# A change to a kernel

A Trainium2 kernel in raw Bass. Each change is traced through the code before it is run; then its result is given, and at the end why.

## The inputs

The reference program's inputs, by name, type and shape:

~~~text
x: float32 [8, 256, 1024]
itok_B_2_6: int32 [8]
itok_B_1_7: int32 [8]
L0_cond_W_gate: float32 [2752, 1024]
L0_cond_W_up: float32 [2752, 1024]
L0_cond_W_down: float32 [1024, 2752]
L0_cond_A_gate: float32 [1, 16, 16, 1024]
L0_cond_B_gate: float32 [1, 16, 2752, 16]
L0_cond_A_up: float32 [1, 16, 16, 1024]
L0_cond_B_up: float32 [1, 16, 2752, 16]
L0_cond_A_down: float32 [1, 16, 16, 2752]
L0_cond_B_down: float32 [1, 16, 1024, 16]
L1_cond_weight: float32 [1024, 1024]
L1_cond_bias: float32 [1024]
L1_cond_lora_a_weights: float32 [8, 16, 1024]
L1_cond_lora_b_weights: float32 [8, 1024, 16]
L1_cond_scaling_factors: float32 [8]
~~~

## The kernel

This version passes the check below. Parts that the changes do not touch are left out, as marked.

~~~python
from contextlib import ExitStack
import concourse.bass as bass
from concourse import mybir
F32 = mybir.dt.float32
F32R = mybir.dt.float32r
ACT = mybir.ActivationFunctionType
ALU = mybir.AluOpType
P = 128
Q = 32
# ... lines 10 to 15 stand in the diff
        self.before, self.body, self.turns = before, body, turns
        self.total = before + turns * body + after
    def at(self, h, s, n):
        if s is BEFORE:
            return h * self.total + n
        if s is AFTER:
            return h * self.total + (self.before + self.turns * self.body + n)
        return h * self.total + s * self.body + (self.before + n)
def build(nc, x, l0_index, l1_index, w_gate, w_up, w_down, a_gate, b_gate, a_up, b_up, a_down, b_down,
          w_out, bias_in, a_out, b_out, scale_in, out):
    NB, NS, H = x.shape
    F = w_gate.shape[0]
    R = a_gate.shape[2]
    HALVES = 2
    BH = NB // HALVES
    T = BH * NS
    TT = 512
    NT = T // TT
    KT = H // P
    HQ = H // NQ
    FB = 256
    TURNS = F // FB - 1
    MR = F % FB // NQ * NQ // 2
    QR = MR // Q
    ADDS = KT + 1
    assert (NS, TT, 2 * R, F % FB, F // FB) == (256, 2 * NS, Q, 2 * MR, 10) and MR == 96
    assert l0_index.shape[0] == NB and NT == 2 and KT == 8
    tokens = x.rearrange("b s h -> (b s) h")
    out_tokens = out.rearrange("b s h -> (b s) h")
    with ExitStack() as ctx:
        def sbuf(name, shape, dtype=F32):
            return ctx.enter_context(nc.sbuf_tensor(name, shape, dtype))
        def sem(name):
            return ctx.enter_context(nc.semaphore(name))
        X = sbuf("X", [P, 2, KT, T], F32R)
        acc = sbuf("acc", [P, ADDS, T])
        act = sbuf("act", [P, 2, 2, T], F32R)
        Wd = sbuf("Wd", [P, 2, 2, KT, P], F32R)
        Wk = [sbuf(f"Wk{j}", [P, 2, KT, P], F32R) for j in range(2)]
        raw = [sbuf(f"raw{j}", [P, 1024]) for j in range(RAW)]
# ... lines 56 to 62 stand in the diff
        stage = [sbuf(f"stage{j}", [P, 16, 64]) for j in range(2)]
        bias = sbuf("bias", [P, KT])
# ... lines 65 to 68 left out
        ps = [ctx.enter_context(nc.psum_tensor(f"ps{j}", [P, T], F32)) for j in range(4)]
        raw_full = [sem(f"raw_full{j}") for j in range(RAW)]
        turned_full = [sem(f"turned_full{j}") for j in range(TURNED)]
        hi_full = [sem(f"hi_full{j}") for j in range(TURNED)]
        lo_full = [sem(f"lo_full{j}") for j in range(TURNED)]
        wk_used = [[sem(f"wk_used{j}{g}") for g in range(2)] for j in range(2)]
        ad_loaded, ad_turned, ad_hi, ad_full = (sem(n) for n in ("ad_loaded", "ad_turned", "ad_hi", "ad_full"))
        unit_done = [[sem(f"unit_done{w}{c}") for c in range(2)] for w in range(2)]
        silu_done = [sem(f"silu_done{c}") for c in range(2)]
        mult_done = [sem(f"mult_done{c}") for c in range(2)]
        act_hi = [sem(f"act_hi{c}") for c in range(2)]
        act_full = [sem(f"act_full{c}") for c in range(2)]
# ... lines 81 to 111 stand in the diff
            return 2 + i % 2
# ... lines 113 to 122 stand in the diff
                    return [sp.value_load(flat[:, bass.ds(h * BH + b, 1)], min_val=0, max_val=rows - 1)
                            for b in range(BH)]
                l0 = indices(l0_index, a_gate.shape[1])
                l1 = indices(l1_index, a_out.shape[0])
                def slot(s, n):
# ... lines 128 to 141 stand in the diff
                def load_rows(s, n, w, group, step, nq):
                    buf, full = slot(s, n)
# ... lines 144 to 160 left out
                def load_b_pair(s, n, b_all, index, p):
                    buf, full = slot(s, n)
                    for b in range(2):
                        src = b_all[bass.ds(index[2 * p + b], 1), :, :].rearrange("o (i j) r -> (o i) (j r)", i=Q)
                        for m in range(2):
                            sp.dma_start(buf[0:Q, b * 512 + m * 256:b * 512 + (m + 1) * 256],
# ... lines 167 to 188 stand in the diff
                    load_rows(s, 4, w_up, (b + 1) * (FB // Q), 2, nq)
                    load_b(s, 5, b_up, (b + 1) * FB, 2 * nq)
# ... lines 191 to 205 stand in the diff
                load_b(BEFORE, 13, b_up, 0, 8)
                load_rows(BEFORE, 14, w_gate, 1, 2, NQ)
# ... lines 208 to 210 left out
                load_turn(AFTER, TURNS, QR)
                load_down(AFTER, 8, 0, (BLOCKS - 1) * FB, QR)
# ... lines 213 to 220 stand in the diff
                    factor = scale_in.rearrange("(n o) -> n o", o=1)[bass.ds(l1[b], 1), :]
                    sp.dma_start(buf[0:Q, b:b + 1], factor.to_broadcast([Q, 1]),
                                 allow_slow_non_contiguous=True).then_inc(full, 16)
# ... lines 224 to 228 left out
        def places(item, g, j, m, k_out=0):
            src, ks = turned[j], slice(4 * g, 4 * g + 4)
            if item in ("G", "U", "O"):
                wk = Wk[{"G": 0, "U": 1, "O": k_out % 2}[item]]
                return (src[:, 0:KT * m].rearrange("p (k m) -> p k m", k=KT)[:, ks, :],
                        [wk[:, 0, ks, 0:m]], wk[:, 1, ks, 0:m])
            if item in ("Agu0", "Agu1", "Al"):
                wk = Wk[0 if item == "Agu0" else 1][:, 0, ks, :].rearrange("p k (w l r) -> p k w l r", w=2, l=2)
                return (src[:, 0:512].rearrange("p (k w r) -> p k w r", k=KT, w=2)[:, ks, :, :],
                        [wk[:, :, :, 0, :]], wk[:, :, :, 1, :])
            if item in ("D0", "D1"):
                e = int(item[1])
                hi_lo = [Wd[0:m, g, l, :, e * 64:(e + 1) * 64].rearrange("p k (q i) -> p q k i", q=2)
                         for l in range(2)]
                return (src[0:m, g * 512:(g + 1) * 512].rearrange("p (q k i) -> p q k i", q=2, k=KT),
                        [hi_lo[0]], hi_lo[1])
            if item in ("Bg", "Bu"):
                w, nq = "gu".index(item[1]), m // Q
                rows = [Bf[r * Q:(r + 1) * Q, w, g, :, 0:m].rearrange("p w (q i) -> p w q i", q=nq)
# ... lines 248 to 253 stand in the diff
            home = Wk[0][:, p] if item[1] == "d" else Wd[:, 0, p]
            rows = [home[r * Q:(r + 1) * Q, ks, :].rearrange("p k (q i) -> p q k i", q=NQ) for r in range(3)]
            return (src[0:Q, :].rearrange("p (q k i) -> p q k i", q=NQ, k=KT)[:, :, ks, :], rows[0:2], rows[2])
# ... lines 257 to 288 stand in the diff
                        for home in homes:
# ... lines 290 to 306 stand in the diff
                def t_high(w, n):
                    eng.wait_ge(t_masked, h * T_CHAINS + n + 1)
                    nc.scalar.activation(Tm[w][0:Q, :], work[w][0:Q, :], ACT.Copy)
                    nc.scalar.activation(Tm[w][2 * Q:3 * Q, :], work[w][0:Q, :], ACT.Copy).then_inc(t_hi, 1)
                def turn(s, b, m):
# ... lines 312 to 320 left out
                    hi(s, 5, "Bu", b + 1, m)
# ... lines 322 to 345 stand in the diff
                act_high(0, BLOCKS - 1)
# ... lines 347 to 352 left out
                act_high(1, BLOCKS - 1)
# ... lines 354 to 368 stand in the diff
                hi(AFTER, 17, "Bl1")
# ... lines 370 to 376 stand in the diff
                            eng.dma_start(rows.rearrange("(t i) m -> i t m", i=Q),
                                          stage[m][q * Q:(q + 1) * Q, :, :]).then_inc(out_stored[m], 16)
                for k in range(KT):
                    if k + 2 < KT:
                        hi(AFTER, 18 + k, "O", k + 2)
                    if k % 2 and k > 1:
# ... lines 383 to 391 stand in the diff
            eng.affine_select(out=parity[:, :, 0], in_=parity[:, :, 0], compare_op=ALU.is_ge, fill=0.0,
                              base=R - 1, pattern=[[0, 2]], channel_multiplier=-1).then_inc(pick_set, 1)
            eng.affine_select(out=parity[:, :, 1], in_=parity[:, :, 1], compare_op=ALU.is_ge, fill=0.0,
                              base=-R, pattern=[[0, 2]], channel_multiplier=1).then_inc(pick_set, 1)
            eng.wait_ge(pick_set, 3)
            nc.gpsimd.tensor_scalar(pick_half[:, :], pick[:, :], 0.5, None, ALU.mult).then_inc(pick_ready, 1)
            with eng.Fori(0, HALVES) as h:
                def lo(s, n, item, at=0, m=P):
                    j, before = turned_at(h, s, n)
                    across = item[0] == "B"
# ... lines 402 to 408 stand in the diff
                        if item == "scale":
                            nc.gpsimd.tensor_tensor(home, homes[0], pick[:, 2 * g:2 * g + 2],
                                                    ALU.mult).then_inc(lo_full[j], 1)
                        else:
                            nc.gpsimd.tensor_tensor(home, src, homes[0].bitcast(F32),
                                                    ALU.subtract).then_inc(lo_full[j], 1)
                        if across:
                            item_full(eng, h, s, n, granules=g + 1)
                def ad_low(b, m):
# ... lines 418 to 439 stand in the diff
                lo(AFTER, 8, "D0", m=MR)
# ... lines 441 to 443 left out
                lo(AFTER, 11, "Bd1")
# ... lines 445 to 451 stand in the diff
                lo(AFTER, 17, "Bl1")
                for k in range(2, KT):
# ... lines 454 to 474 stand in the diff
                            src[0:nq * Q, :].rearrange("p (g c i) -> p c g i", g=16, c=2))
# ... lines 476 to 482 left out
                    elif item == "scale":
                        last = nc.vector.tensor_copy(dst[0:Q, 0:BH], src[0:Q, 0:BH])
                    else:
                        last = nc.vector.transpose(
# ... lines 487 to 502 stand in the diff
                    eng.wait_ge(act_hi[c], h * BLOCKS + b + 1)
                    nc.vector.tensor_tensor(act[:, c, 1, :], work[c][:, :], act[:, c, 0, :].bitcast(F32),
                                            ALU.subtract).then_inc(act_full[c], 1)
                def t_sum(src, w, n, factors):
# ... lines 507 to 512 left out
                    last.then_inc(t_masked, 1)
                def t_low(w, n):
                    eng.wait_ge(t_hi, h * T_CHAINS + n + 1)
                    nc.vector.tensor_tensor(Tm[w][Q:2 * Q, :], work[w][0:Q, :], Tm[w][0:Q, :].bitcast(F32),
                                            ALU.subtract).then_inc(t_full, 1)
# ... lines 518 to 524 stand in the diff
                def turn(s, b, nq):
# ... lines 526 to 534 left out
                    turn_item(s, 5, "Bu", nq)
# ... lines 536 to 569 stand in the diff
                turn(AFTER, TURNS, QR)
# ... lines 571 to 579 left out
                turn_item(AFTER, AL, "Al")
# ... lines 581 to 589 stand in the diff
                    add_down(b, i)
# ... lines 591 to 597 left out
                eng.wait_ge(bias_loaded, NQ * 16)
# ... lines 599 to 618 stand in the diff
                def tok(p):
                    return slice(p * TT, (p + 1) * TT)
# ... lines 621 to 628 left out
                def over_width(dst, j, m, item, stop=False):
                    for k in range(KT):
# ... lines 631 to 637 stand in the diff
                            last.then_inc(wk_used[j][k // 4], 1)
# ... lines 639 to 642 left out
                def units(c, b, m, items, b_items):
# ... lines 644 to 652 stand in the diff
                        eng.wait_ge(t_full, h * T_CHAINS + w + 1)
                        adapter(dst, lambda p: Bf[:, w, c, p, 0:m], Tm[w]).then_inc(unit_done[w][c], 1)
                def down_tile(b, i, m, stop=True):
# ... lines 656 to 666 left out
                                         stop=(stop and c == 1))
# ... lines 668 to 675 stand in the diff
                    units(1, b, P, [(s, -2), (s, -1)], [(s, -5), (s, -3)])
                    units(0, b + 1, m, [(s, 2), (s, 4)], [(s, 3), (s, 5)])
                    down_operands(s, b, 0)
# ... lines 679 to 700 stand in the diff
                b = BLOCKS - 1
# ... lines 702 to 719 stand in the diff
                            eng.wait_ge(t_full, h * T_CHAINS + 3)
                            item_full(eng, h, AFTER, 10)
# ... lines 722 to 731 stand in the diff
                                          X[:, l, k, tok(p)], start=(k == 0 and l == 0),
                                          stop=(k == KT - 1 and l == 1))
                    if k % 4 == 3:
                        last.then_inc(wk_used[1][k // 4], 1)
# ... lines 736 to 746 stand in the diff
                            eng.wait_ge(t_full, h * T_CHAINS + 4)
                            item_full(eng, h, AFTER, 16)
                            item_full(eng, h, AFTER, 17)
                        adapter(ps[(k - 2) % 4], lambda p: Wd[0:3 * Q, 0, p, k - 2, :], Tm[0]
                                ).then_inc(out_done, 1)
# ... lines 752 to 773 left out
~~~

## The check

Each version is built for the chip and then run in the instruction-level simulator with its race detector on. The run must end, and the outputs must be finite and agree with the reference within bounds. A version can fail by a data race, a semaphore race, a deadlock, NaN or inf, wrong values, a read of memory that it has not written, or a refusal by the build. The simulator fills memory that was never written with NaN and refuses most reads of bytes that still belong to an earlier tile. The race detector takes semaphore waits and drains, with what follows from them, as order. Queue order serves between TensorE's matmuls and transposes, except in the row-tile case below; on another engine it does not order a compute instruction's write after an earlier compute instruction's read, whatever the distance. It also counts as data races, when nothing orders them, two engines on one PSUM bank and 32-partition quadrant, reads included; two matmuls from different row tiles of one tiling mode into one bank and quadrant; and two Pool instructions in which different Q7 cores both read or both write the same 16 partitions, the cores being counted from each operand's start partition. A wait on an engine's compute instruction covers its earlier compute instructions. Most reads of SBUF or PSUM bytes last written under another tensor's name are refused, padding included.

## Change 1, to the kernel above

~~~diff
--- before.py
+++ after.py
@@ -10,6 +10,7 @@
 NQ = P // Q
 RAW = 4
 TURNED = 2
+START = 1
 BEFORE, AFTER = "before", "after"
 class Tally:
     def __init__(self, before, body, after, turns):
@@ -56,7 +57,7 @@
         turned = [sbuf(f"turned{j}", [P, 1024]) for j in range(TURNED)]
         work = [sbuf(f"work{j}", [P, T]) for j in range(2)]
         Bf = sbuf("Bf", [96, 2, 2, 2, P], F32R)
-        Ad_raw = sbuf("Ad_raw", [P, 2, 64])
+        Ad_raw = sbuf("Ad_raw", [2 * Q, FB])
         Ad_turned = sbuf("Ad_turned", [P, 2, 2, Q])
         Ad = sbuf("Ad", [P, 2, 2, 2, Q], F32R)
         Tm = [sbuf(f"Tm{j}", [96, T], F32R) for j in range(2)]
@@ -81,31 +82,31 @@
         t_copied, t_summed, t_masked, t_hi, t_full = (sem(n) for n in (
             "t_copied", "t_summed", "t_masked", "t_hi", "t_full"))
         down_done, down_added = sem("down_done"), sem("down_added")
-        acc_zeroed, x_turned, x_hi, x_full = (sem(n) for n in ("acc_zeroed", "x_turned", "x_hi", "x_full"))
+        acc_set, x1_hi, x1_full = sem("acc_set"), sem("x1_hi"), sem("x1_full")
         out_done, out_added, out_turned = (sem(n) for n in ("out_done", "out_added", "out_turned"))
         out_stored = [sem(f"out_stored{m}") for m in range(2)]
         bias_loaded, pick_set, pick_ready = (sem(n) for n in ("bias_loaded", "pick_set", "pick_ready"))
         BLOCKS = TURNS + 2
-        RAW_BEFORE, TURN_ITEMS, RAW_AFTER = 16, 8, 24
+        ITEMS_BEFORE, TURN_ITEMS, ITEMS_AFTER = 16, 8, 24
         X_PIECES = 8
-        A_DMAS, DMAS = 4 * NQ, 4
-        AL, LAST = 12, 8
-        raw_dmas = {BEFORE: [A_DMAS] * NT + [DMAS] * (RAW_BEFORE - NT), "turn": [DMAS] * TURN_ITEMS,
-                    AFTER: [DMAS] * AL + [A_DMAS] + [DMAS] * (RAW_AFTER - AL - 1)}
+        AGU = [0, 5]
+        X_AT = [1, 2, 3, 4, 6, 7, 8, 9]
+        AL = 12
+        DMAS = 4
+        FIRST_ITEMS = ["Agu0", "x0", "x1", "x2", "x3", "Agu1", "x4", "x5", "x6", "x7", "G", "Bg", "U", "Bu"]
         WK_USED = [1 + 2 * BLOCKS + KT // 2, 1 + 2 * BLOCKS + 1 + KT // 2]
         DOWNS = BLOCKS * ADDS
         T_CHAINS = 4
-        def raw_loaded(h, s, n):
-            j = n % RAW
-            per = {part: sum(d[j::RAW]) * 16 for part, d in raw_dmas.items()}
-            part = s if isinstance(s, str) else "turn"
-            return Tally(per[BEFORE], per["turn"], per[AFTER], TURNS).at(h, s, sum(raw_dmas[part][j:n + 1:RAW]) * 16)
+        def in_ring(ring, h, s, n):
+            return n % ring, Tally(ITEMS_BEFORE // ring, TURN_ITEMS // ring, ITEMS_AFTER // ring, TURNS).at(
+                h, s, n // ring)
         def turned_at(h, s, n):
-            t = TURN_ITEMS // TURNED
-            return n % TURNED, Tally(t, t, RAW_AFTER // TURNED, TURNS).at(h, s, n // TURNED)
+            return in_ring(TURNED, h, s, n)
+        def by_vector(n, item):
+            return item[0] == "x" and n % 2 == 0
         def item_full(eng, h, s, n, granules=2):
             j, before = turned_at(h, s, n)
-            eng.wait_ge(lo_full[j], before * 2 + granules)
+            eng.wait_ge(lo_full[j], START + before * 2 + granules)
         def down_pair(b, i):
             if isinstance(b, int) and b == BLOCKS - 1:
                 return 2 if i == 0 else (2 + i) % 4
@@ -113,10 +114,6 @@
         block = ctx.enter_context(nc.Block())
         @block.sync
         def _(sp):
-            for q in range(NQ):
-                sp.dma_start(bias[q * Q:(q + 1) * Q, :],
-                             bias_in.rearrange("(q k i) -> q i k", q=NQ, k=KT)[q],
-                             allow_slow_non_contiguous=True).then_inc(bias_loaded, 16)
             with sp.Fori(0, HALVES) as h:
                 def indices(table, rows):
                     flat = table.rearrange("(o n) -> o n", o=1)
@@ -128,14 +125,10 @@
                     last = n - RAW
                     if s is BEFORE and last < 0:
                         for j in range(TURNED):
-                            sp.wait_ge(turned_full[j], turned_at(h, BEFORE, 0)[1])
-                    elif s is BEFORE and NT <= last < NT + X_PIECES:
-                        sp.wait_ge(x_turned, h * X_PIECES + (last - NT + 1))
+                            sp.wait_ge(turned_full[j], START + turned_at(h, BEFORE, 0)[1])
                     else:
-                        if s is BEFORE and last >= NT:
-                            last -= X_PIECES
                         j, before = turned_at(h, s, last)
-                        sp.wait_ge(turned_full[j], before + 1)
+                        sp.wait_ge(turned_full[j], START + before + 1)
                     return raw[n % RAW], raw_full[n % RAW]
                 def quadrants(nq):
                     return [(q, 0, 8) for q in range(nq)] if nq == 4 else [(0, 0, 8), (1, 0, 8), (2, 0, 4), (2, 4, 8)]
@@ -167,22 +160,19 @@
                                          src[:, m * 256:(m + 1) * 256]).then_inc(full, 16)
                 def load_a(s, n, parts):
                     buf, full = slot(s, n)
-                    for a_all, index, g, col in parts:
-                        for c in range(NQ):
-                            src = a_all[bass.ds(index, 1), :, c * HQ:(c + 1) * HQ].rearrange("o r m -> (o r) m")
-                            sp.dma_start(buf[c * Q + g * R:c * Q + (g + 1) * R, col:col + HQ], src
-                                         ).then_inc(full, 16)
+                    for g, (a_all, index) in enumerate(parts):
+                        sp.dma_start(buf[g * R:(g + 1) * R, :],
+                                     a_all[bass.ds(index, 1), :, :].rearrange("o r m -> (o r) m")
+                                     ).then_inc(full, 16)
                 def load_ad(f0, nq):
                     for b in range(BH):
-                        for q, lo, hi in quadrants(nq):
-                            src = a_down[0, bass.ds(l0[b], 1), :, bass.ds(f0 + q * 64 + 8 * lo, 8 * (hi - lo))]
-                            at = q * Q + b % 2 * R
-                            sp.dma_start(Ad_raw[at:at + R, b // 2, 8 * lo:8 * hi],
-                                         src.rearrange("o r m -> (o r) m")).then_inc(ad_loaded, 16)
+                        src = a_down[0, bass.ds(l0[b], 1), :, bass.ds(f0, nq * 64)]
+                        sp.dma_start(Ad_raw[b * R:(b + 1) * R, 0:nq * 64],
+                                     src.rearrange("o r m -> (o r) m")).then_inc(ad_loaded, 16)
                 def load_turn(s, b, nq):
                     load_down(s, 0, 0, b * FB, NQ)
                     load_down(s, 1, 1, b * FB, NQ)
-                    sp.wait_ge(ad_turned, h * BLOCKS + b)
+                    sp.wait_ge(ad_turned, START + h * BLOCKS + b)
                     load_ad(b * FB, NQ)
                     load_rows(s, 2, w_gate, (b + 1) * (FB // Q), 2, nq)
                     load_b(s, 3, b_gate, (b + 1) * FB, 2 * nq)
@@ -191,15 +181,15 @@
                     load_rows(s, 6, w_gate, (b + 1) * (FB // Q) + 1, 2, nq)
                     load_rows(s, 7, w_up, (b + 1) * (FB // Q) + 1, 2, nq)
                 for p in range(NT):
-                    load_a(BEFORE, p, [(a, l0[2 * p + b], b, w * HQ)
-                                       for w, a in enumerate((a_gate[0], a_up[0])) for b in range(2)])
-                for n in range(X_PIECES):
-                    first_col, first_token = n // 4 * 128, n % 4 * 256
-                    buf, full = slot(BEFORE, NT + n)
-                    for c in range(NQ):
-                        src = tokens[bass.ds(h * T + first_token, 256), c * HQ + first_col:c * HQ + first_col + 128]
-                        sp.dma_start(buf[c * Q:(c + 1) * Q, :].rearrange("i (t m) -> i t m", t=8),
-                                     src.rearrange("(t i) m -> i t m", i=Q)).then_inc(full, 16)
+                    load_a(BEFORE, AGU[p], [(a, l0[2 * p + b]) for a in (a_gate[0], a_up[0]) for b in range(2)])
+                    for n in range(4 * p, 4 * p + 4):
+                        first_col, first_token = n // 4 * 128, n % 4 * 256
+                        buf, full = slot(BEFORE, X_AT[n])
+                        for c in range(NQ):
+                            col = c * HQ + first_col
+                            src = tokens[bass.ds(h * T + first_token, 256), col:col + 128]
+                            sp.dma_start(buf[c * Q:(c + 1) * Q, :].rearrange("i (t m) -> i t m", t=8),
+                                         src.rearrange("(t i) m -> i t m", i=Q)).then_inc(full, 16)
                 load_rows(BEFORE, 10, w_gate, 0, 2, NQ)
                 load_b(BEFORE, 11, b_gate, 0, 8)
                 load_rows(BEFORE, 12, w_up, 0, 2, NQ)
@@ -213,8 +203,8 @@
                 load_down(AFTER, 9, 1, (BLOCKS - 1) * FB, QR)
                 load_b_pair(AFTER, 10, b_down[0], l0, 0)
                 load_b_pair(AFTER, 11, b_down[0], l0, 1)
-                load_a(AFTER, AL, [(a_out, l1[b], b % 2, b // 2 * HQ) for b in range(BH)])
-                sp.wait_ge(ad_turned, h * BLOCKS + (BLOCKS - 1))
+                load_a(AFTER, AL, [(a_out, l1[b]) for b in range(BH)])
+                sp.wait_ge(ad_turned, START + h * BLOCKS + (BLOCKS - 1))
                 buf, full = slot(AFTER, 13)
                 load_ad((BLOCKS - 1) * FB, QR)
                 for b in range(BH):
@@ -248,6 +238,11 @@
                         for r in range(3)]
                 return (src[0:Q, 0:2 * FB].rearrange("p (w q c i) -> p w q c i", w=2, q=NQ, c=2)[:, :, 0:nq, g, :],
                         rows[0:2], rows[2])
+            if item[0] == "x":
+                n = int(item[1])
+                ks, ts = slice(n // 4 * 4 + 2 * g, n // 4 * 4 + 2 * g + 2), slice(n % 4 * 256, n % 4 * 256 + 256)
+                return (src[:, :].rearrange("p (k t) -> p k t", k=4)[:, 2 * g:2 * g + 2, :],
+                        [X[:, 0, ks, ts]], X[:, 1, ks, ts])
             if item == "scale":
                 return src[0:Q, 2 * g:2 * g + 2], [scale_row[:, 2 * g:2 * g + 2]], pick_scale[:, 2 * g:2 * g + 2]
             p = int(item[2])
@@ -257,32 +252,37 @@
         @block.scalar
         def _(act_eng):
             eng = act_eng
+            for sem_ in (*silu_done, *out_stored):
+                eng.sem_inc(sem_, START)
             with eng.Fori(0, HALVES) as h:
                 def home_free(item, g, n):
                     if item in ("Agu0", "Agu1"):
-                        eng.wait_ge(out_done, h * KT)
+                        p = int(item[3])
+                        eng.wait_ge(wk_used[p][g], START + h * WK_USED[p])
+                    elif item[0] == "x":
+                        eng.wait_ge(wk_used[1][int(item[1]) // 4], START + h * WK_USED[1])
                     elif item == "G":
-                        eng.wait_ge(wk_used[0][g], h * WK_USED[0] + n + 1)
+                        eng.wait_ge(wk_used[0][g], START + h * WK_USED[0] + n + 1)
                     elif item == "U":
-                        eng.wait_ge(wk_used[1][g], h * WK_USED[1] + n + 1)
+                        eng.wait_ge(wk_used[1][g], START + h * WK_USED[1] + n + 1)
                     elif item in ("Bg", "Bu"):
-                        eng.wait_ge(unit_done["gu".index(item[1])][g], h * BLOCKS + n)
+                        eng.wait_ge(unit_done["gu".index(item[1])][g], START + h * BLOCKS + n)
                     elif item in ("D0", "D1"):
-                        eng.wait_ge(down_done, h * DOWNS + n * ADDS)
-                        eng.wait_ge(out_done, h * KT)
+                        eng.wait_ge(down_done, START + h * DOWNS + n * ADDS)
+                        eng.wait_ge(out_done, START + h * KT)
                     elif item in ("Bd0", "Bd1"):
                         for gg in range(2):
-                            eng.wait_ge(wk_used[0][gg], h * WK_USED[0] + (1 + 2 * BLOCKS))
+                            eng.wait_ge(wk_used[0][gg], START + h * WK_USED[0] + (1 + 2 * BLOCKS))
                     elif item == "Al":
-                        eng.wait_ge(wk_used[1][g], h * WK_USED[1] + (1 + 2 * BLOCKS))
+                        eng.wait_ge(wk_used[1][g], START + h * WK_USED[1] + (1 + 2 * BLOCKS))
                     elif item == "O":
-                        eng.wait_ge(wk_used[n % 2][g], h * WK_USED[n % 2] + (1 + n % 2 + 2 * BLOCKS + n // 2))
-                        eng.wait_ge(down_done, h * DOWNS + DOWNS)
+                        eng.wait_ge(wk_used[n % 2][g], START + h * WK_USED[n % 2] + (1 + n % 2 + 2 * BLOCKS + n // 2))
+                        eng.wait_ge(down_done, START + h * DOWNS + DOWNS)
                     elif item in ("Bl0", "Bl1"):
-                        eng.wait_ge(down_done, h * DOWNS + DOWNS)
+                        eng.wait_ge(down_done, START + h * DOWNS + DOWNS)
                 def hi(s, n, item, at=0, m=P):
                     j, before = turned_at(h, s, n)
-                    eng.wait_ge(turned_full[j], before + 1)
+                    eng.wait_ge(turned_full[j], START + before + 1)
                     for g in range(2):
                         home_free(item, g, at)
                         src, homes, _ = places(item, g, j, m, at)
@@ -290,17 +290,17 @@
                             last = nc.scalar.activation(home, src, ACT.Copy)
                         last.then_inc(hi_full[j], 1)
                 def silu(c, b):
-                    eng.wait_ge(unit_done[0][c], h * BLOCKS + b + 1)
-                    eng.wait_ge(act_full[c], h * BLOCKS + b)
+                    eng.wait_ge(unit_done[0][c], START + h * BLOCKS + b + 1)
+                    eng.wait_ge(act_full[c], START + h * BLOCKS + b)
                     eng.wait_ge(t_full, h * T_CHAINS + (c + 1))
                     nc.scalar.activation(work[c][:, :], ps[2 * c][:, :], ACT.Silu).then_inc(silu_done[c], 1)
                 def act_high(c, b):
-                    eng.wait_ge(mult_done[c], h * BLOCKS + b + 1)
-                    eng.wait_ge(down_done, h * DOWNS + b * ADDS)
+                    eng.wait_ge(mult_done[c], START + h * BLOCKS + b + 1)
+                    eng.wait_ge(down_done, START + h * DOWNS + b * ADDS)
                     nc.scalar.activation(act[:, c, 0, :], work[c][:, :], ACT.Copy).then_inc(act_hi[c], 1)
                 def ad_high(b, m):
-                    eng.wait_ge(ad_turned, h * BLOCKS + b + 1)
-                    eng.wait_ge(down_done, h * DOWNS + b * ADDS)
+                    eng.wait_ge(ad_turned, START + h * BLOCKS + b + 1)
+                    eng.wait_ge(down_done, START + h * DOWNS + b * ADDS)
                     nc.scalar.activation(Ad[0:m, :, :, 0, :], Ad_turned[0:m, :, :, :], ACT.Copy).then_inc(ad_hi, 1)
                 def t_copy(src, w):
                     nc.scalar.activation(work[w][0:Q, :], src, ACT.Copy).then_inc(t_copied, 1)
@@ -322,24 +322,16 @@
                     silu(0, b + 1)
                     hi(s, 6, "G", 2 * b + 3, m)
                     hi(s, 7, "U", 2 * b + 3, m)
-                hi(BEFORE, 0, "Agu0")
-                hi(BEFORE, 1, "Agu1")
-                for n in range(X_PIECES):
-                    ks, ts = slice(n // 4 * 4, n // 4 * 4 + 4), slice(n % 4 * 256, n % 4 * 256 + 256)
-                    eng.wait_ge(x_turned, h * X_PIECES + n + 1)
-                    nc.scalar.activation(X[:, 0, ks, ts], acc[:, ks, ts], ACT.Copy).then_inc(x_hi, 1)
-                hi(BEFORE, 2, "G", 0)
-                hi(BEFORE, 3, "Bg", 0)
-                hi(BEFORE, 4, "U", 0)
-                hi(BEFORE, 5, "Bu", 0)
-                eng.wait_ge(wk_used[1][1], h * WK_USED[1] + 1)
+                for n, item in enumerate(FIRST_ITEMS):
+                    hi(BEFORE, n, item)
+                eng.wait_ge(wk_used[1][1], START + h * WK_USED[1] + 1)
                 t_copy(ps[2][Q:2 * Q, :], 0)
                 t_copy(ps[2][3 * Q:4 * Q, :], 1)
                 t_high(0, 0)
                 t_high(1, 1)
                 silu(0, 0)
-                hi(BEFORE, 6, "G", 1)
-                hi(BEFORE, 7, "U", 1)
+                hi(BEFORE, 14, "G", 1)
+                hi(BEFORE, 15, "U", 1)
                 with eng.Fori(0, TURNS) as s:
                     turn(s, s, P)
                 turn(AFTER, TURNS, MR)
@@ -354,15 +346,15 @@
                 hi(AFTER, AL, "Al")
                 hi(AFTER, 13, "scale")
                 last_block = h * DOWNS + (BLOCKS - 1) * ADDS
-                eng.wait_ge(down_added, last_block + 1)
-                eng.wait_ge(act_full[1], h * BLOCKS + BLOCKS)
+                eng.wait_ge(down_added, START + last_block + 1)
+                eng.wait_ge(act_full[1], START + h * BLOCKS + BLOCKS)
                 t_copy(acc[Q:2 * Q, KT, :], 1)
                 t_high(1, 2)
                 for k in range(KT):
-                    eng.wait_ge(down_added, last_block + 2 + k)
-                    nc.scalar.activation(X[:, 0, k, :], acc[:, k, :], ACT.Copy).then_inc(x_hi, 1)
+                    eng.wait_ge(down_added, START + last_block + 2 + k)
+                    nc.scalar.activation(X[:, 0, k, :], acc[:, k, :], ACT.Copy).then_inc(x1_hi, 1)
                 hi(AFTER, 14, "O", 0)
-                eng.wait_ge(wk_used[1][1], h * WK_USED[1] + (2 + 2 * BLOCKS))
+                eng.wait_ge(wk_used[1][1], START + h * WK_USED[1] + (2 + 2 * BLOCKS))
                 t_copy(ps[3][Q:2 * Q, :], 0)
                 hi(AFTER, 15, "O", 1)
                 hi(AFTER, 16, "Bl0")
@@ -370,7 +362,7 @@
                 t_high(0, 3)
                 def store(pair):
                     for m in range(2):
-                        eng.wait_ge(out_turned, h * KT + (2 * pair + m + 1))
+                        eng.wait_ge(out_turned, START + h * KT + (2 * pair + m + 1))
                         for q in range(NQ):
                             col = q * HQ + pair * 2 * Q
                             rows = out_tokens[bass.ds(h * T + m * TT, TT), col:col + 2 * Q]
@@ -383,9 +375,15 @@
                         store((k - 3) // 2)
                 store(KT // 2 - 1)
             for m in range(2):
-                eng.wait_ge(out_stored[m], HALVES * (KT // 2) * NQ * 16)
+                eng.wait_ge(out_stored[m], START + HALVES * (KT // 2) * NQ * 16)
         @block.gpsimd
         def _(eng):
+            for sem_ in (*lo_full, ad_full):
+                eng.sem_inc(sem_, START)
+            for q in range(NQ):
+                eng.dma_start(bias[q * Q:(q + 1) * Q, :],
+                              bias_in.rearrange("(q k i) -> q i k", q=NQ, k=KT)[q],
+                              allow_slow_non_contiguous=True).then_inc(bias_loaded, 16)
             eng.memset(pick[:, :], 1.0).then_inc(pick_set, 1)
             eng.wait_ge(pick_set, 1)
             parity = pick[:, :].rearrange("p (w b) -> p w b", b=2)
@@ -402,7 +400,7 @@
                     if across:
                         item_full(eng, h, s, n - 1)
                         if item == "Bd0":
-                            eng.wait_ge(ad_full, h * BLOCKS + BLOCKS)
+                            eng.wait_ge(ad_full, START + h * BLOCKS + BLOCKS)
                     for g in range(2):
                         eng.wait_ge(hi_full[j], before * 2 + (g + 1))
                         src, homes, home = places(item, g, j, m, at)
@@ -418,22 +416,31 @@
                     eng.wait_ge(ad_hi, h * BLOCKS + b + 1)
                     nc.gpsimd.tensor_tensor(Ad[0:m, :, :, 1, :], Ad_turned[0:m, :, :, :],
                                             Ad[0:m, :, :, 0, :].bitcast(F32), ALU.subtract).then_inc(ad_full, 1)
-                def x_low(ks, ts, n):
-                    eng.wait_ge(x_hi, h * (X_PIECES + KT) + n + 1)
-                    nc.gpsimd.tensor_tensor(X[:, 1, ks, ts], acc[:, ks, ts], X[:, 0, ks, ts].bitcast(F32),
-                                            ALU.subtract).then_inc(x_full, 1)
+                def x1_low(k):
+                    eng.wait_ge(x1_hi, h * KT + k + 1)
+                    nc.gpsimd.tensor_tensor(X[:, 1, k, :], acc[:, k, :], X[:, 0, k, :].bitcast(F32),
+                                            ALU.subtract).then_inc(x1_full, 1)
+                def acc_start(ks):
+                    for k in ks:
+                        nc.gpsimd.tensor_tensor(acc[:, k, :], X[:, 0, k, :].bitcast(F32),
+                                                X[:, 1, k, :].bitcast(F32), ALU.add).then_inc(acc_set, 1)
                 def turn(s, b, m):
                     lo(s, 0, "D0")
                     lo(s, 1, "D1")
                     ad_low(b, P)
                     for n, item in enumerate(("G", "Bg", "U", "Bu", "G", "U")):
                         lo(s, 2 + n, item, m=m)
-                lo(BEFORE, 0, "Agu0")
-                lo(BEFORE, 1, "Agu1")
-                for n in range(X_PIECES):
-                    x_low(slice(n // 4 * 4, n // 4 * 4 + 4), slice(n % 4 * 256, n % 4 * 256 + 256), n)
-                for n, item in enumerate(("G", "Bg", "U", "Bu", "G", "U")):
-                    lo(BEFORE, 2 + n, item)
+                for n, item in enumerate(FIRST_ITEMS):
+                    if not by_vector(n, item):
+                        lo(BEFORE, n, item)
+                eng.wait_ge(out_turned, START + h * KT)
+                for n in X_AT[-2:]:
+                    item_full(eng, h, BEFORE, n)
+                acc_start(range(0, 4))
+                lo(BEFORE, 14, "G")
+                acc_start(range(4, 6))
+                lo(BEFORE, 15, "U")
+                acc_start(range(6, 8))
                 with eng.Fori(0, TURNS) as s:
                     turn(s, s, P)
                 turn(AFTER, TURNS, MR)
@@ -445,7 +452,7 @@
                 lo(AFTER, AL, "Al")
                 lo(AFTER, 13, "scale")
                 for k in range(KT):
-                    x_low(k, slice(0, T), X_PIECES + k)
+                    x1_low(k)
                 lo(AFTER, 14, "O", 0)
                 lo(AFTER, 15, "O", 1)
                 lo(AFTER, 16, "Bl0")
@@ -454,21 +461,30 @@
                     lo(AFTER, 16 + k, "O", k)
         @block.vector
         def _(eng):
+            for sem_ in (*turned_full, ad_turned, *act_full, *mult_done, down_added, out_turned, out_added):
+                eng.sem_inc(sem_, START)
             with eng.Fori(0, HALVES) as h:
                 def turn_item(s, n, item, nq=NQ):
-                    raw_n = n + X_PIECES if s is BEFORE and n >= NT else n
                     j, before = turned_at(h, s, n)
-                    eng.wait_ge(raw_full[raw_n % RAW], raw_loaded(h, s, raw_n))
-                    eng.wait_ge(lo_full[j], before * 2)
-                    src, dst = raw[raw_n % RAW], turned[j]
+                    jr, loaded = in_ring(RAW, h, s, n)
+                    eng.wait_ge(raw_full[jr], (loaded + 1) * (DMAS * 16))
+                    eng.wait_ge(lo_full[j], START + before * 2)
+                    src, dst = raw[jr], turned[j]
                     if item in ("G", "U", "O"):
                         last = nc.vector.transpose(
                             dst[:, 0:KT * nq * Q].rearrange("p (k q i) -> p k q i", k=KT, q=nq),
                             src[:, 0:nq * HQ].rearrange("p (q k i) -> p k q i", q=nq, k=KT))
                     elif item in ("Agu0", "Agu1", "Al"):
-                        last = nc.vector.transpose(
-                            dst[:, 0:512].rearrange("p (k w i) -> p k w i", k=KT, w=2),
-                            src[:, 0:512].rearrange("p (w k i) -> p k w i", w=2, k=KT))
+                        for w in range(2):
+                            for q in range(NQ):
+                                last = nc.vector.transpose(
+                                    dst[q * Q:(q + 1) * Q, 0:512].rearrange(
+                                        "p (k w i) -> p k w i", k=KT, w=2)[:, :, w, :],
+                                    src[w * Q:(w + 1) * Q, q * HQ:(q + 1) * HQ].rearrange(
+                                        "p (k i) -> p k i", k=KT))
+                    elif item[0] == "x":
+                        last = nc.vector.transpose(dst[:, :].rearrange("p (k t i) -> p k t i", k=4, t=8),
+                                                   src[:, :].rearrange("p (t k i) -> p k t i", t=8, k=4))
                     elif item in ("D0", "D1"):
                         last = nc.vector.transpose(
                             dst[0:nq * Q, :].rearrange("p (c g i) -> p c g i", c=2, g=16),
@@ -487,16 +503,25 @@
                             dst[0:Q, :].rearrange("p (i j) -> p j i", j=Q),
                             src[0:Q, :].rearrange("p (b j r) -> p j b r", b=2, r=R))
                     last.then_inc(turned_full[j], 1)
+                def item_low(n, item):
+                    j, before = turned_at(h, BEFORE, n)
+                    for g in range(2):
+                        eng.wait_ge(hi_full[j], before * 2 + (g + 1))
+                        src, homes, home = places(item, g, j, P)
+                        nc.vector.tensor_tensor(home, src, homes[0].bitcast(F32), ALU.subtract
+                                                ).then_inc(lo_full[j], 1)
                 def turn_ad(b, nq):
-                    m = nq * Q
                     eng.wait_ge(ad_loaded, (h * BLOCKS + b + 1) * BH * DMAS * 16)
-                    eng.wait_ge(ad_full, h * BLOCKS + b)
-                    nc.vector.transpose(Ad_turned[0:m, :, :, :],
-                                        Ad_raw[0:m, :, :].rearrange("p w (c i) -> p c w i", c=2)
-                                        ).then_inc(ad_turned, 1)
+                    eng.wait_ge(ad_full, START + h * BLOCKS + b)
+                    for w in range(NT):
+                        for q in range(nq):
+                            last = nc.vector.transpose(
+                                Ad_turned[q * Q:(q + 1) * Q, :, w, :],
+                                Ad_raw[w * Q:(w + 1) * Q, q * 64:(q + 1) * 64].rearrange("p (c i) -> p c i", c=2))
+                    last.then_inc(ad_turned, 1)
                 def multiply(c, b):
-                    eng.wait_ge(unit_done[1][c], h * BLOCKS + b + 1)
-                    eng.wait_ge(silu_done[c], h * BLOCKS + b + 1)
+                    eng.wait_ge(unit_done[1][c], START + h * BLOCKS + b + 1)
+                    eng.wait_ge(silu_done[c], START + h * BLOCKS + b + 1)
                     nc.vector.tensor_tensor(work[c][:, :], work[c][:, :], ps[2 * c + 1][:, :], ALU.mult
                                             ).then_inc(mult_done[c], 1)
                 def act_low(c, b):
@@ -518,7 +543,7 @@
                 def add_down(b, i):
                     base = h * DOWNS + b * ADDS
                     pair = down_pair(b, i)
-                    eng.wait_ge(down_done, base + i + 1)
+                    eng.wait_ge(down_done, START + base + i + 1)
                     dst = acc[0:2 * Q, KT, :] if i == 0 else acc[:, i - 1, :]
                     src = ps[pair][0:2 * Q, :] if i == 0 else ps[pair][:, :]
                     nc.vector.tensor_tensor(dst, dst, src, ALU.add).then_inc(down_added, 1)
@@ -536,34 +561,23 @@
                     turn_item(s, 6, "G", nq)
                     turn_item(s, 7, "U", nq)
                     multiply(0, b + 1)
-                    eng.wait_ge(down_added, h * DOWNS + b * ADDS)
+                    eng.wait_ge(down_added, START + h * DOWNS + b * ADDS)
+                    eng.wait_ge(acc_set, h * (KT + 1) + (KT + 1))
                     for i in range(ADDS):
                         add_down(b, i)
-                eng.wait_ge(out_turned, h * KT)
-                nc.vector.memset(acc[0:2 * Q, KT, :], 0.0).then_inc(acc_zeroed, 1)
-                turn_item(BEFORE, 0, "Agu0")
-                turn_item(BEFORE, 1, "Agu1")
-                for n in range(X_PIECES):
-                    raw_n = NT + n
-                    src = raw[raw_n % RAW]
-                    eng.wait_ge(raw_full[raw_n % RAW], raw_loaded(h, BEFORE, raw_n))
-                    ks, ts = slice(n // 4 * 4, n // 4 * 4 + 4), slice(n % 4 * 256, n % 4 * 256 + 256)
-                    nc.vector.transpose(acc[:, ks, ts].rearrange("p k (t i) -> p k t i", i=Q),
-                                        src[:, :].rearrange("p (t k i) -> p k t i", t=8, k=4)
-                                        ).then_inc(x_turned, 1)
-                turn_item(BEFORE, 2, "G")
-                turn_item(BEFORE, 3, "Bg")
-                turn_item(BEFORE, 4, "U")
-                turn_item(BEFORE, 5, "Bu")
+                eng.wait_ge(out_turned, START + h * KT)
+                nc.vector.memset(acc[0:2 * Q, KT, :], 0.0).then_inc(acc_set, 1)
+                for n, item in enumerate(FIRST_ITEMS):
+                    turn_item(BEFORE, n, item)
+                    if n and by_vector(n - 1, FIRST_ITEMS[n - 1]):
+                        item_low(n - 1, FIRST_ITEMS[n - 1])
                 eng.wait_ge(pick_ready, 1)
                 t_sum(ps[2][0:Q, :], 0, 0, pick_half)
                 t_sum(ps[2][2 * Q:3 * Q, :], 1, 1, pick_half)
                 t_low(0, 0)
                 t_low(1, 1)
-                turn_item(BEFORE, 6, "G")
-                turn_item(BEFORE, 7, "U")
-                eng.wait_ge(x_turned, h * X_PIECES + X_PIECES)
-                eng.wait_ge(acc_zeroed, h + 1)
+                turn_item(BEFORE, 14, "G")
+                turn_item(BEFORE, 15, "U")
                 multiply(0, 0)
                 with eng.Fori(0, TURNS) as s:
                     turn(s, s, NQ)
@@ -581,9 +595,9 @@
                 turn_item(AFTER, 13, "scale")
                 turn_item(AFTER, 14, "O")
                 turn_item(AFTER, 15, "O")
-                eng.wait_ge(down_added, h * DOWNS + b * ADDS)
+                eng.wait_ge(down_added, START + h * DOWNS + b * ADDS)
                 add_down(b, 0)
-                eng.wait_ge(down_added, h * DOWNS + (b * ADDS + 1))
+                eng.wait_ge(down_added, START + h * DOWNS + (b * ADDS + 1))
                 t_sum(acc[0:Q, KT, :], 1, 2, pick_half)
                 t_low(1, 2)
                 for i in range(1, ADDS):
@@ -599,20 +613,22 @@
                 for k in range(KT):
                     if k + 4 < KT:
                         turn_item(AFTER, 20 + k, "O")
-                    eng.wait_ge(out_done, h * KT + k + 1)
+                    eng.wait_ge(out_done, START + h * KT + k + 1)
                     nc.vector.scalar_tensor_tensor(out=acc[:, k, :], in0=ps[k % 4][:, :], scalar=bias[:, k:k + 1],
                                                    in1=acc[:, k, :], op0=ALU.add, op1=ALU.add
                                                    ).then_inc(out_added, 1)
                     if k % 2:
-                        eng.wait_ge(out_added, h * KT + k + 1)
+                        eng.wait_ge(out_added, START + h * KT + k + 1)
                         for m in range(2):
-                            eng.wait_ge(out_stored[m], h * (KT // 2 * NQ * 16) + k // 2 * (NQ * 16))
+                            eng.wait_ge(out_stored[m], START + h * (KT // 2 * NQ * 16) + k // 2 * (NQ * 16))
                             nc.vector.transpose(
                                 stage[m][:, :, :].rearrange("p t (k i) -> p t k i", k=2),
                                 acc[:, k - 1:k + 1, m * TT:(m + 1) * TT].rearrange("p k (t i) -> p t k i", i=Q)
                             ).then_inc(out_turned, 1)
         @block.tensor
         def _(eng):
+            for sem_ in (*wk_used[0], *wk_used[1], *unit_done[0], *unit_done[1], down_done, out_done):
+                eng.sem_inc(sem_, START)
             with eng.Fori(0, HALVES) as h:
                 def matmul(dst, stationary, moving, start=False, stop=False):
                     return nc.tensor.matmul(dst, stationary, moving, start=start, stop=stop)
@@ -631,7 +647,7 @@
                         if k % 4 == 0:
                             item_full(eng, h, *item, granules=k // 4 + 1)
                         if item[0] is AFTER and item[1] >= AL:
-                            eng.wait_ge(x_full, h * (X_PIECES + KT) + (X_PIECES + k + 1))
+                            eng.wait_ge(x1_full, h * KT + (k + 1))
                         last = three(dst, Wk[j][:, 0, k, 0:m], Wk[j][:, 1, k, 0:m],
                                      [X[:, 0, k, :], X[:, 1, k, :]], start=(k == 0), stop=(stop and k == KT - 1))
                         if k % 4 == 3:
@@ -644,9 +660,9 @@
                     for w in range(2):
                         dst = ps[2 * c + w][0:m, :]
                         if c == 0:
-                            eng.wait_ge(silu_done[0] if w == 0 else mult_done[0], h * BLOCKS + b)
+                            eng.wait_ge(silu_done[0] if w == 0 else mult_done[0], START + h * BLOCKS + b)
                         else:
-                            eng.wait_ge(down_added, h * DOWNS + b * ADDS)
+                            eng.wait_ge(down_added, START + h * DOWNS + b * ADDS)
                             eng.wait_ge(t_summed, h * T_CHAINS + 2)
                         over_width(dst, w, m, items[w])
                         item_full(eng, h, *b_items[w], granules=c + 1)
@@ -668,8 +684,8 @@
                     return last
                 def down_operands(s, b, first):
                     for c in range(2):
-                        eng.wait_ge(act_full[c], h * BLOCKS + b + 1)
-                    eng.wait_ge(ad_full, h * BLOCKS + b + 1)
+                        eng.wait_ge(act_full[c], START + h * BLOCKS + b + 1)
+                    eng.wait_ge(ad_full, START + h * BLOCKS + b + 1)
                     item_full(eng, h, s, first)
                     item_full(eng, h, s, first + 1)
                 def turn(s, b, m):
@@ -679,22 +695,22 @@
                     base = h * DOWNS + b * ADDS
                     for i in range(ADDS):
                         if i < 2:
-                            eng.wait_ge((silu_done, mult_done)[i][1], h * BLOCKS + b + 1)
+                            eng.wait_ge((silu_done, mult_done)[i][1], START + h * BLOCKS + b + 1)
                         else:
-                            eng.wait_ge(down_added, base + (i - 1))
+                            eng.wait_ge(down_added, START + base + (i - 1))
                         down_tile(b, i, P).then_inc(down_done, 1)
-                eng.wait_ge(out_added, h * KT)
-                for p in range(NT):
-                    for k in range(KT):
-                        if k % 4 == 0:
-                            item_full(eng, h, BEFORE, p, granules=k // 4 + 1)
-                            eng.wait_ge(x_full, h * (X_PIECES + KT) + (k + 4))
-                        for l in range(2):
-                            last = matmul(ps[2][:, tok(p)], Wk[p][:, 0, k, :], X[:, l, k, tok(p)],
-                                          start=(k == 0 and l == 0), stop=(k == KT - 1 and l == 1))
-                        if k % 4 == 3:
-                            last.then_inc(wk_used[p][k // 4], 1)
-                units(0, 0, P, [(BEFORE, 2), (BEFORE, 4)], [(BEFORE, 3), (BEFORE, 5)])
+                eng.wait_ge(out_added, START + h * KT)
+                for kq in range(2):
+                    for p in range(NT):
+                        item_full(eng, h, BEFORE, AGU[p], granules=kq + 1)
+                        for n in X_AT[4 * kq + 2 * p:4 * kq + 2 * p + 2]:
+                            item_full(eng, h, BEFORE, n)
+                        for k in range(4 * kq, 4 * kq + 4):
+                            for l in range(2):
+                                last = matmul(ps[2][:, tok(p)], Wk[p][:, 0, k, :], X[:, l, k, tok(p)],
+                                              start=(k == 0 and l == 0), stop=(k == KT - 1 and l == 1))
+                        last.then_inc(wk_used[p][kq], 1)
+                units(0, 0, P, [(BEFORE, 10), (BEFORE, 12)], [(BEFORE, 11), (BEFORE, 13)])
                 with eng.Fori(0, TURNS) as s:
                     turn(s, s, P)
                 turn(AFTER, TURNS, MR)
@@ -702,18 +718,18 @@
                 units(1, b, MR, [(AFTER, 6), (AFTER, 7)], [(AFTER, 3), (AFTER, 5)])
                 down_operands(AFTER, b, 8)
                 base = h * DOWNS + b * ADDS
-                eng.wait_ge(silu_done[1], h * BLOCKS + BLOCKS)
+                eng.wait_ge(silu_done[1], START + h * BLOCKS + BLOCKS)
                 down_tile(b, 0, MR).then_inc(down_done, 1)
                 for k in range(KT + 2):
                     if k < KT:
                         if k == 0:
-                            eng.wait_ge(mult_done[1], h * BLOCKS + BLOCKS)
+                            eng.wait_ge(mult_done[1], START + h * BLOCKS + BLOCKS)
                         elif k == 1:
-                            eng.wait_ge(silu_done[0], h * BLOCKS + BLOCKS)
+                            eng.wait_ge(silu_done[0], START + h * BLOCKS + BLOCKS)
                         elif k == 2:
-                            eng.wait_ge(mult_done[0], h * BLOCKS + BLOCKS)
+                            eng.wait_ge(mult_done[0], START + h * BLOCKS + BLOCKS)
                         else:
-                            eng.wait_ge(down_added, base + (k - 2))
+                            eng.wait_ge(down_added, START + base + (k - 2))
                         down_tile(b, k + 1, MR, stop=False)
                     if k >= 2:
                         if k == 2:
@@ -722,10 +738,10 @@
                             item_full(eng, h, AFTER, 11)
                         adapter(ps[down_pair(b, k - 1)], lambda p: Wk[0][0:3 * Q, p, k - 2, :], Tm[1]
                                 ).then_inc(down_done, 1)
-                eng.wait_ge(down_added, base + 6)
+                eng.wait_ge(down_added, START + base + 6)
                 item_full(eng, h, AFTER, AL)
                 for k in range(KT):
-                    eng.wait_ge(x_full, h * (X_PIECES + KT) + (X_PIECES + k + 1))
+                    eng.wait_ge(x1_full, h * KT + (k + 1))
                     for p in range(NT):
                         for l in range(2):
                             last = matmul(ps[3][0:2 * Q, tok(p)], Wk[1][:, 0, k, p * 2 * Q:(p + 1) * 2 * Q],
@@ -736,11 +752,11 @@
                 for k in range(KT + 2):
                     if k < KT:
                         if k < 3:
-                            eng.wait_ge(down_added, base + (7 + k))
+                            eng.wait_ge(down_added, START + base + (7 + k))
                         elif k == 3:
                             eng.wait_ge(t_summed, h * T_CHAINS + 4)
                         else:
-                            eng.wait_ge(out_added, h * KT + (k - 3))
+                            eng.wait_ge(out_added, START + h * KT + (k - 3))
                         over_width(ps[k % 4], k % 2, P, (AFTER, 14 + k + (2 if k >= 2 else 0)))
                     if k >= 2:
                         if k == 2:
~~~

### Trace

1. Hunks in order.
 - START = 1 is added. `Ad_raw` becomes [64, 256]. `acc_set`, `x1_hi` and `x1_full` replace the old x semaphores.
 - The tallies become one `in_ring` with DMAS = 4 for every raw item. FIRST_ITEMS, AGU, X_AT and `by_vector` are new.
 - SP: the bias load leaves; `slot` is simplified; `load_a` and `load_ad` issue one DMA per adapter; x pieces interleave with Agu.
 - `places` gets "x". Scalar: `sem_inc` of START, new `home_free` waits, a hi loop over FIRST_ITEMS.
 - Pool: `sem_inc`, the bias DMAs, `x1_low`, `acc_start`. Vector: `sem_inc`, an x transpose, A transposes per quadrant, `item_low`, `turn_ad`, `acc_set`. PE: `sem_inc`, Agu matmuls split by kq.

2. Raw counts. `in_ring(RAW, ...)` expects `(loaded + 1) * (DMAS * 16)`, so every item must have four DMAs. `load_a` has four parts (gate and up for two b's, or four b's of a_out), an x piece has four c's, and `load_b_pair` has 2 by 2. The ring tallies are 16/4, 8/4, 24/4 for raw and 8, 4, 12 for turned. Item 5 waits raw_full[1] for 2*64, after items 1 and 5. These agree.

3. Raw reuse. For n = 4, `last` = 0 and SP waits turned_full[0] >= 1+0+1, which item 0's transpose gives. For n = 9, `last` = 5: turned_full[1] >= 1+2+1, met by items 1, 3, 5. For n < 4, h = 1, the wait is 1+56 on both, meaning all of half 0 is turned. In a turn, `last` = -4 floors to -2, and 8-2 = 6 names BEFORE item 12. Reuse is protected.

4. Contents of the A items. Rows w*32+g*16 of raw hold adapter w, g. The eight transposes send `src[w*Q:(w+1)*Q, q*HQ:...]` to quadrant q, column (k, w, i), which is the old layout. Each has one SBUF input and 32-partition starts. Only rows 0 to 63 are read, all DMA-written. Al has b//2 as w and b%2 as g, as before. The x transpose gives (k, t, i) with 4*8*32 = 1024, matching `"p (k t) -> p k t"`.

5. Can two engines on lo_full race? Vector handles x at n = 2, 4, 6, 8, all ring 0. Its `item_low(2)` waits hi_full[0] >= 3, which needs turn_item(2), which waited lo_full[0] >= 3 (START plus Pool's two for item 0). Pool's lo(10) needs hi of 10, hence turn_item(10), hence lo_full[0] >= 11. The increments are chained, and Pool's START precedes them. The vector order turn 2, turn 3, low 2, turn 4 has no cycle, since turn 4 needs only low 2.

6. X reuse. For half 1, hi of x waits wk_used[1][g'] >= 1 + WK_USED[1]. The increments per half are 1 (Agu1) + 2*BLOCKS + 1 (Al) + 4 (odd O), which is the constant. The last O, k = 7, uses Wk[1], so the earlier TensorE reads of that X half are also over. `item_low` inherits this through hi_full.

7. Agu matmuls. kq 0, p 0 waits items 0, 1, 2; p 1 waits 5, 3, 4; kq 1 waits 6, 7 and then 8, 9. Tokens p*512 match x pieces 0,1 / 2,3. The two open groups in ps[2] are 512 fp32 columns apart, one bank each, so `start` of one leaves the other's written bits alone, by the zero-region rule of the Trainium skill's PSUM page.

8. acc. Pool waits `out_turned` >= 1+h*8 and X items 8 and 9, then adds hi and lo for eight k's; vector's memset adds one. `acc_set` reaches 9 per half, and the wait is h*9+9, the full total, before the first `add_down`. Half 1's increments lie behind half 0's stores. Later overwrites of X follow `down_added`, which follows this wait. Ordered.

9. START offsets. out_stored receives 1 from Scalar, then DMA increments from Scalar's queue; waits are 1 + multiples of 64. The Trainium skill's DMA page asks that a DMA semaphore be 0 at first use, so this is doubtful style, but the arithmetic still demands full completion. It lies late in the half in any case.

10. The adapter-down load. Now `load_ad` runs `for b in range(BH)` with one `sp.dma_start(Ad_raw[b * R:(b + 1) * R, 0:nq * 64], ...).then_inc(ad_loaded, 16)`. With BH = 4 that is 4*16 = 64 per block. The old body also looped over `quadrants(nq)`, four entries, giving 16 DMAs and 256. What does the reader ask? `turn_ad` keeps, as a context line, `eng.wait_ge(ad_loaded, (h * BLOCKS + b + 1) * BH * DMAS * 16)`, and DMAS is still 4. For h = 0, b = 0 it asks for 256; block 0 supplies 64.

11. Can later blocks fill the gap? In `load_turn`, SP waits `ad_turned >= START + h * BLOCKS + b` before `load_ad`. For b = 0 this is 1, met by vector's START. For b = 1 it is 2, which needs the first `turn_ad` transpose. That transpose stands behind the wait for 256. So ad_loaded stays at 64. `load_ad` is the only printed incrementer, called once in `load_turn` and once after; its calls match the old ones, whose count 256 was exact.

12. Consequences. Vector stops in turn 0, Scalar's `ad_high(0)` waits `ad_turned >= 2`, Pool's `ad_low` waits ad_hi, PE's `down_operands` waits `ad_full >= 2`, and SP waits at b = 1. No engine can free another. The geometry of `turn_ad` itself closes: rows w*32 hold b pairs and columns q*64 give (c, i).

13. Weighing. The stall is certain on every schedule in the first turn of half 0. Nothing found before it (x items, lo_full shared by two engines, acc_set) is unordered; out_stored's START would only matter later. The forecast is a deadlock: `turn_ad` waits for 256 on a semaphore that can reach only 64.

Verdict before the run: it deadlocks (chance of passing: 3 in 100).

### Result

The version deadlocked.

~~~text
DeadlockException: Deadlock detected!
simulate(): machine quiescent with 41 timeline(s) still parked — deadlock:
  core 0 I-1086: parked on SemWait { wait: SyncWait { sync_type: semaphore, id: 115, ant_name: Some("ad_turned"), wait_mode: sem_ge_reg, wait_value: None, wait_reg: Some("Activation_tmp_1048") }, receive_overhead_ns: 4 }
  core 0 I-1855: parked on SemWait { wait: SyncWait { sync_type: semaphore, id: 116, ant_name: Some("ad_hi"), wait_mode: sem_ge_reg, wait_value: None, wait_reg: Some("Pool_tmp_1852") }, receive_overhead_ns: 35 }
  core 0 I-3360: parked on SemWait { wait: SyncWait { sync_type: semaphore, id: 108, ant_name: Some("lo_full0"), wait_mode: sem_ge_reg, wait_value: None, wait_reg: Some("PE_tmp_3357") }, receive_overhead_ns: 29 }
~~~

## Trying a fix

Steps 10 and 11 found this. The message parks instruction I-1086 on `ad_turned` and I-1855 on `ad_hi`, as step 12 lists. The wait of `turn_ad` still multiplies by `DMAS`, so its count must match one 16 for each of the `BH` loads.

~~~diff
--- before.py
+++ after.py
@@ -512,5 +512,5 @@
                                                 ).then_inc(lo_full[j], 1)
                 def turn_ad(b, nq):
-                    eng.wait_ge(ad_loaded, (h * BLOCKS + b + 1) * BH * DMAS * 16)
+                    eng.wait_ge(ad_loaded, (h * BLOCKS + b + 1) * BH * 16)
                     eng.wait_ge(ad_full, START + h * BLOCKS + b)
                     for w in range(NT):
~~~

Each block now supplies 64 and `turn_ad` asks for 64 more per block, across both halves. SP loads the next block only after `ad_turned`, so no later DMA can fill an earlier count. The remaining risk is a second fault behind the stall, such as the START on `out_stored` or an ordering of `acc` and `X` in half 1. The printed waits appear to cover both, so a pass is likely. Chance of passing: 87 in 100.

The patched version passed the check.

The pass confirms the recount and the forecast. It covers the simulator only, and the patched version was not run on a chip. The patch cures the fault: `turn_ad` still waits for every adapter load issued so far, and no overlap or part of the change is given up. Mending `load_ad` instead, by splitting its DMAs again, would take back the merge. START on `out_stored` and the new `acc` order passed along with it.

## Why change 1 failed

The deciding rule is code arithmetic: a wait may not ask for more than can be incremented while it is still held. Before the change, one DMA per adapter and entry of `quadrants(nq)` made the supply equal to `BH * DMAS * 16`, which met the wait exactly. The three printed lines of the message name neither vector nor `ad_loaded`; that wait is read from the code, and the pass of the one-line patch bears it out. A chip would hang too, since the Trainium skill's page on hangs names unsatisfiable semaphore waits; not run.

The trace in hindsight. The forecast of a deadlock was right. Steps 10 and 11 decided it.

Step 12, "PE's `down_operands` waits `ad_full >= 2`": false. PE parks on `lo_full0`; `units(0, b + 1, ...)` comes first and needs item 2, whose low half Pool writes only after `ad_low`.

Step 12, "SP waits at b = 1": false. SP stops in turn 0: the slot of `load_rows(s, 6, ...)` needs item 2 of that turn turned. Vector turns item 2 only after `turn_ad`. The place of `turn_ad` among vector's left-out lines was not named.

Step 8, "Half 1's increments lie behind half 0's stores": false. They wait `out_turned` >= 9, the transposes into `stage`.

The patched version keeps step 9's START on `out_stored`, and the order in steps 5 to 8; its pass settles them for the simulator only. On a chip step 9's doubt stays open.

To carry over. When a change merges or splits DMAs that count on one semaphore, recount the increments per round and compare them with every wait on it, including waits left as unchanged context that use a shared constant such as `DMAS`.
